# Padding the support staging buffer to the table's row stride, so that whole table rows are stored

A Trainium2 kernel in raw Bass, reviewed for correctness before it was run.

## The reference

~~~python
import numpy as np
import jax
import jax.numpy as jnp
def _softmax(x, axis=-1):
    return jax.nn.softmax(x, axis=axis)
def _gelu(x):
    return jax.nn.gelu(x, approximate=True)
def _silu(x):
    return jax.nn.silu(x)
def _sigmoid(x):
    return jax.nn.sigmoid(x)
def _layernorm(x, axis=-1, eps=1e-5):
    m = jnp.mean(x, axis=axis, keepdims=True)
    v = jnp.var(x, axis=axis, keepdims=True)
    return (x - m) / jnp.sqrt(v + eps)
def _scatter_add(tgt, idx, src, axis=0):
    return tgt.at[idx].add(src)
def _segment_sum(src, seg, n):
    return jax.ops.segment_sum(src, seg, n)
kernel_name = 'mk_adj_preln_d1_adj_256_ce24c2'
def setup_inputs(seed: int = 0):
    np.random.seed(seed)
    _w = jnp.asarray
    def _rec_inputs():
        import jax
        import jax.numpy as jnp
        _gk = jax.random.key(seed)
        x = -0.000929 + 1 * jax.random.normal(jax.random.fold_in(_gk, 1), (8192, 256), jnp.float32)
        _a = jax.random.bernoulli(jax.random.fold_in(_gk, 2), 0.000488281, (8192, 8192))
        adj = _a.astype(jnp.int32)
        return x, adj
    x, adj = _rec_inputs()
    def _L0_gnn_setup():
        import jax, jax.numpy as jnp
        import numpy as np
        N, IN_F, H, D = (4096, 256, 4, 64)
        NEG_SLOPE = 0.2
        key = jax.random.key(seed)
        ks = jax.random.split(key, 8)
        s_w = 1.0 / np.sqrt(H * D)
        s_u = 1.0
        return {'inputs': jax.random.normal(ks[0], (N, IN_F), jnp.float32), 'adj_mat': jax.random.randint(ks[1], (N, N), 0, 2, jnp.int32), 'weight': jax.random.normal(ks[2], (IN_F, H * D), jnp.float32) * s_w, 'weight_u': jax.random.normal(ks[3], (H, D, 1), jnp.float32) * s_u, 'weight_v': jax.random.normal(ks[4], (H, D, 1), jnp.float32) * s_u, 'bias': jax.random.normal(ks[5], (1, H * D), jnp.float32) * s_w, 'proj_w': jax.random.normal(ks[6], (H * D, IN_F), jnp.float32) * (1.0 / np.sqrt(IN_F)), 'proj_b': jax.random.normal(ks[7], (H * D,), jnp.float32) * (1.0 / np.sqrt(IN_F))}
    _L0_gnn_all = _L0_gnn_setup()
    _L0_gnn_in = {k: v for k, v in _L0_gnn_all.items() if k in ('weight', 'weight_u', 'weight_v', 'bias', 'proj_w', 'proj_b', )}
    del _L0_gnn_all
    return {
        "x": x,
        "adj": adj,
        "L0_gnn_weight": _L0_gnn_in["weight"],
        "L0_gnn_weight_u": _L0_gnn_in["weight_u"],
        "L0_gnn_weight_v": _L0_gnn_in["weight_v"],
        "L0_gnn_bias": _L0_gnn_in["bias"],
        "L0_gnn_proj_w": _L0_gnn_in["proj_w"],
        "L0_gnn_proj_b": _L0_gnn_in["proj_b"],
    }
def reference(x, adj, L0_gnn_weight, L0_gnn_weight_u, L0_gnn_weight_v, L0_gnn_bias, L0_gnn_proj_w, L0_gnn_proj_b):
    import jax
    import jax.numpy as jnp
    def _L0_gnn_ref(inputs, adj_mat, weight, weight_u, weight_v, bias, proj_w, proj_b):
        import jax, jax.numpy as jnp
        import numpy as np
        N, IN_F, H, D = (4096, 256, 4, 64)
        NEG_SLOPE = 0.2
        support = (inputs @ weight).reshape(-1, H, D).transpose(1, 0, 2)
        f1 = jnp.einsum('hnd,hd->hn', support, weight_u[..., 0])[:, None, :]
        f2 = jnp.einsum('hnd,hd->hn', support, weight_v[..., 0])[:, :, None]
        scores = jax.nn.leaky_relu(f1 + f2, NEG_SLOPE)
        masked = scores * adj_mat.astype(scores.dtype)
        mask = masked != 0
        neg_inf = jnp.asarray(-jnp.inf, masked.dtype)
        m = jnp.max(jnp.where(mask, masked, neg_inf), axis=2, keepdims=True)
        m = jnp.where(jnp.isfinite(m), m, jnp.zeros_like(m))
        e = jnp.where(mask, jnp.exp(masked - m), jnp.zeros_like(masked))
        denom = e.sum(axis=2, keepdims=True)
        attn = jnp.where(denom > 0, e / jnp.where(denom > 0, denom, 1.0), jnp.zeros_like(e))
        out = jnp.einsum('hnm,hmd->hnd', attn, support)
        out = out.transpose(1, 0, 2).reshape(-1, H * D)
        out = out + bias
        out = out + inputs @ proj_w.T + proj_b
        return out
    h = jnp.maximum(_layernorm(x, axis=-1), 0.0)
    x = x + _L0_gnn_ref(h, adj, L0_gnn_weight, L0_gnn_weight_u, L0_gnn_weight_v, L0_gnn_bias, L0_gnn_proj_w, L0_gnn_proj_b)
    return x
_drawn_inputs = setup_inputs
def setup_inputs(seed=0):
    import zlib
    import numpy as np
    out = dict(_drawn_inputs(seed))
    spreads = {}
    factors = {}
    for name, (base, spread) in spreads.items():
        noise = np.random.default_rng([zlib.crc32(name.encode()), seed]).standard_normal(out[name].shape)
        drawn = base * np.exp(spread * noise) if base else spread * noise
        out[name] = jnp.asarray(drawn.astype(out[name].dtype))
    for name, factor in factors.items():
        out[name] = (out[name] * factor).astype(out[name].dtype)
    return out
~~~

## The kernel before

This version passed the check below.

Parts that the change does not touch are left out, as marked.

~~~python
from contextlib import ExitStack
import concourse.bass as bass
from concourse import mybir
ALU = mybir.AluOpType
ACT = mybir.ActivationFunctionType
F32 = mybir.dt.float32
BF16 = mybir.dt.bfloat16
I32 = mybir.dt.int32
U32 = mybir.dt.uint32
AX_X = mybir.AxisListType.X
P = 128
SLOTS = 16
OWN = 5
SPILL = SLOTS - OWN
BLOCKS = OWN + 1
BITS = 8
LOAD = 4
UNITS = 4
HELD = 6
GS = 2
ALONE = 4
RING = 3
FIRST = 16
LAST = 16383
NEG = -1e30
SLOPE = 0.2
EPS = 1e-5
class Steps:
    def __init__(self, sem):
        self.sem, self.n = sem, 0
    def __call__(self, ins):
        ins.then_inc(self.sem, 1)
        self.n += 1
        return self.n
def gat_kernel(nc, x, adj, weight, weight_u, weight_v, bias, proj_wT, proj_b, out):
    N, D = x.shape
    H, HD = weight_u.shape[0], weight_u.shape[1]
    HF = H * HD
    KC = D // P
    TILES = N // P
    WORDS = N // BITS
    ROWS_STEP = P // BITS
    UT = BITS // UNITS
    BANKS = WORDS // 512
    CANDS = 64
    SEG = WORDS // (CANDS // 8)
    ROW = HF + H
    STRIDE = 272
    LOADS = TILES // LOAD
    assert 2 * N - 1 == LAST and LOADS == FIRST
    groups = [(t, GS) for t in range(0, TILES - ALONE, GS)] + [(t, 1) for t in range(TILES - ALONE, TILES)]
    G = len(groups)
    counts = [2, 1] * (G // 2 - 2) + [1] * (ALONE - 1)
    counts += [0] * (G + 2 - len(counts))
    assert sum(counts) == TILES - FIRST
    picks = [list(range(FIRST + sum(counts[:g]), FIRST + sum(counts[:g + 1]))) for g in range(G + 2)]
    for g in range(1, G):
        assert FIRST + sum(counts[:g]) >= groups[g][0] + groups[g][1]
    gathers = [sum(BLOCKS * groups[q][1] for q in range(g % RING, g + 1, RING)) for g in range(G)]
    R_OFF, R_ROW, R_F2, R_F1 = SLOTS, SLOTS + 1, SLOTS + 2, SLOTS + 2 + H
    REC = R_F1 + H
    SENT = R_F1 - OWN
    E_OFF, E_ROW, E_F2 = R_OFF - OWN, R_ROW - OWN, R_F2 - OWN
    with ExitStack() as ctx:
        def sb(name, shape, dt=F32):
            return ctx.enter_context(nc.sbuf_tensor(name, shape, dt))
        def ps(name, shape):
            return ctx.enter_context(nc.psum_tensor(name, shape, F32))
        def sem(name):
            return ctx.enter_context(nc.semaphore(name))
        table_dram = nc.dram_tensor("support_table", (N, STRIDE), F32, kind="Internal").ap()
        table = table_dram[:, 0:ROW]
        table_flat = table_dram.rearrange("n (d o) -> (n d) o", o=1)
        adj_raw = sb("adj_raw", [P, HELD, UT, WORDS], I32)
        base = sb("base", [P, TILES, HF])
        record = sb("record", [P, TILES, REC])
        seg_top = sb("seg_top", [P, CANDS // 8])
        spilled = sb("spilled", [P, TILES], BF16)
        out_tile = sb("out_tile", [P, 4, HF])
        WIDE = RING * GS * BLOCKS * ROW
        att = sb("att", [P, WIDE])
        gathered = att[:, :].rearrange("p (r b k c) -> p r b k c", r=RING, b=GS, k=BLOCKS)
        XN = 2 * LOAD * D
        x_in = att[:, 0:XN].rearrange("p (b i d) -> p b i d", b=2, i=LOAD)
        xhat = att[:, XN:2 * XN].rearrange("p (b i d) -> p b i d", b=2, i=LOAD)
        SN = 2 * 2 * LOAD * ROW
        stage = att[:, 2 * XN:2 * XN + SN].rearrange("p (b h i c) -> p b h i c", b=2, h=2, i=LOAD)
        assert 2 * XN + SN <= WIDE
        uv_tmp = out_tile[:].rearrange("p (q c) d -> p q c d", q=2)
        ident = sb("ident", [P, P])
        ones_f = sb("ones_f", [P, 1])
        ones_b = sb("ones_b", [P, 1], BF16)
        before = sb("before", [P, P], BF16)
        minus_mid = sb("minus_mid", [P, P], BF16)
        w_all = sb("w_all", [P, KC, 2, ROW])
        uv_row = sb("uv_row", [P, 2, HF])
        bias_row = sb("bias_row", [P, HF])
        projb_row = sb("projb_row", [P, HF])
        eps_col = sb("eps_col", [P, 1])
        pack_w = sb("pack_w", [P, BITS, P], BF16)
        pack_i = sb("pack_i", [P, 1], I32)
        pack_blk = sb("pack_blk", [P, ROWS_STEP])
        ones_row = sb("ones_row", [2, P], BF16)
        place = sb("place", [2, WORDS], BF16)
        place_hi = sb("place_hi", [2, WORDS], BF16)
        bit_mask = sb("bit_mask", [P, BITS], I32)
        bit_code = sb("bit_code", [P, BITS], I32)
        bit_ramp = sb("bit_ramp", [P, BITS], I32)
        bit_one = sb("bit_one", [P, BITS], I32)
        edge_odd = sb("edge_odd", [P, P])
        edge_at = sb("edge_at", [P, 1])
        slot_no = sb("slot_no", [P, SPILL])
        row_no = sb("row_no", [P, P])
        hT = sb("hT", [P, 2, KC * P])
        stats = sb("stats", [P, LOAD, 6])
        mean_var = sb("mean_var", [P, LOAD, 2])
        std = sb("std", [P, LOAD])
        rstd = sb("rstd", [P, LOAD])
        cand = sb("cand", [P, CANDS])
        cand_rest = sb("cand_rest", [P, CANDS])
        words = sb("words", [P, 2, SLOTS])
        words_i = sb("words_i", [P, 2 * SLOTS], I32)
        marks = sb("marks", [P, 2 * SLOTS, BITS], I32)
        codes_i = sb("codes_i", [P, 2 * SLOTS, BITS], I32)
        codes = sb("codes", [P, 2, SLOTS * BITS])
        codes_rest = sb("codes_rest", [P, SLOTS * BITS])
        held = sb("held", [P, GS, SPILL])
        slot_pen = sb("slot_pen", [P, RING, GS, SPILL])
        mid = sb("mid", [P, GS])
        reach = sb("reach", [P, GS])
        distance = sb("distance", [P, GS, P])
        onehot = sb("onehot", [P, 2, GS, P])
        onehotT = sb("onehotT", [P, 2, GS, P])
# ... lines 134 to 156 left out
        ps_words = [ps_words0, ps_two]
        ps_proj = [ps_agg, ps_two[:].rearrange("p (k e) -> p k e", k=2)]
        ps_t = [ps_list, ps_score]
        ps_row = ps_score[:, 0:GS * SPILL * H].rearrange("p (b k h) -> p b k h", b=GS, k=SPILL)
# ... lines 161 to 166 left out
        s_uv = sem("weight_uv_ready")
        s_pool_const = sem("pool_constants")
        s_dve_const = sem("dve_constants")
        s_x_in = [sem(f"x_in{b}") for b in range(2)]
# ... lines 171 to 195 left out
        s_idx_spill = sem("spill_indices_ready")
        s_gather = [sem(f"rows_gathered{b}") for b in range(RING)]
        s_score = sem("slot_scores_ready")
        s_row = sem("row_scores_ready")
        s_ref = sem("row_ref_ready")
        s_refe = sem("edge_ref_ready")
        s_shifted = sem("shifted_ready")
        s_exp = sem("exp_ready")
        s_weighted = sem("weighted_ready")
        s_agg = sem("aggregated")
        s_out = sem("out_ready")
        s_stored = [sem(f"out_stored{b}") for b in range(4)]
        s_check = sem("check_ready")
        s_missed = sem("missed_summed")
        s_flag = sem("flag_ready")
        s_gate_dve = sem("gate_dve")
        d_init = sem("dense_tile_ready")
        d_adj_in = sem("dense_adj_in")
        d_diag = sem("dense_f1_diagonal")
        d_f1 = sem("dense_f1_spread")
        d_chain = [sem("dense_max_chain"), sem("dense_sum_chain")]
        d_shift = sem("dense_shifted")
        d_exp = sem("dense_exp")
        d_expT = sem("dense_exp_transposed")
        d_expT_sb = sem("dense_exp_transposed_in_sbuf")
        d_sup_in = sem("dense_support_in")
        d_part = sem("dense_partial_product")
        d_acc = sem("dense_accumulated")
        d_tail = sem("dense_tail_chain")
        d_out = sem("dense_out_ready")
        d_stored = sem("dense_out_stored")
        adj_low = adj_raw[:].rearrange("p u s e -> p (u s e)").bitcast(mybir.dt.float8e4).rearrange(
            "p (u s e o) -> p u s e o", u=HELD, s=UT, o=4)[:, :, :, :, 0]
        dn_adj = adj_raw[:, 0:UNITS].rearrange("p u s e -> p (u s e)")
        dn_adjf = att[:, 0:P]
        dn_diag, dn_s, dn_zero, dn_e, dn_eT = (
            att[:, P + q * H * P:P + (q + 1) * H * P].rearrange("p (h m) -> p h m", h=H) for q in range(5))
        dn_rest = att[:, P + 5 * H * P:]
        dn_acc = dn_rest[:, 0:HF]
        dn_sup = dn_rest[:, HF:2 * HF]
        dn_max, dn_part, dn_ref, dn_den, dn_rden = (
            dn_rest[:, 2 * HF + q * H:2 * HF + (q + 1) * H] for q in range(5))
        dn_ones = dn_rest[:, 3 * HF:3 * HF + P]
        ps_f1 = ps_words0[:, 0:H * P].rearrange("p (h m) -> p h m", h=H)
        ps_eT = ps_words0[:, 512:512 + H * P].rearrange("p (h m) -> p h m", h=H)
        adj_v = adj.rearrange("(T u s n) (m e) -> T u (n m) s e", u=UNITS, s=UT, n=ROWS_STEP, m=BITS)
        x_v = x.rearrange("(g i p) d -> g p i d", i=LOAD, p=P)
        table_v = table.rearrange("(g i p) d -> g p i d", i=LOAD, p=P)
        out_v = out.rearrange("(t p) d -> t p d", p=P)
        adj_rows = adj.rearrange("(t p) m -> t p m", p=P)
        table_rows = table[:, 0:HF].rearrange("(t p) d -> t p d", p=P)
        POOL_CONSTS = 22
        W_LOADS = 2 * KC + 4
        block = ctx.enter_context(nc.Block())
        @block.sync
        def _(sp):
            def load_x(g):
                if g >= 2:
                    sp.wait_ge(s_xhat, LOAD * (g - 1))
                    sp.wait_ge(s_basev, LOAD * (g - 1))
                sp.dma_start(x_in[:, g % 2], x_v[g]).then_inc(s_x_in[g % 2], 16)
            def load_adj(t):
                for u in range(UNITS):
                    n = UNITS * t + u
                    if n >= HELD:
                        sp.wait_ge(s_adj_used, n - HELD + 1)
                    sp.dma_start(adj_raw[:, n % HELD], adj_v[t, u]).then_inc(s_adj_in[n % HELD], 16)
            load_x(0)
            for dst, src in ((uv_row[:, 0, :], weight_u.rearrange("h d o -> o (h d)")),
                             (uv_row[:, 1, :], weight_v.rearrange("h d o -> o (h d)")),
                             (bias_row[:, :], bias),
                             (projb_row[:, :], proj_b.rearrange("(o d) -> o d", o=1))):
                sp.dma_start(dst, src.to_broadcast([P, HF])).then_inc(s_w_in, 16)
            for c in range(KC):
                sp.dma_start(w_all[:, c, 0, 0:HF], proj_wT[c * P:(c + 1) * P, :]).then_inc(s_w_in, 16)
                sp.dma_start(w_all[:, c, 1, 0:HF], weight[c * P:(c + 1) * P, :]).then_inc(s_w_in, 16)
            load_adj(0)
            load_x(1)
            load_adj(1)
            for g in range(2, LOADS):
                load_adj(g)
                load_x(g)
            for t in range(LOADS, TILES):
                load_adj(t)
            for b in range(4):
                sp.wait_ge(s_stored[b], 16 * (TILES // 4))
            sp.wait_ge(s_flag, 1)
            with sp.If(sp.value_load(flag[0:1, 0:1], min_val=0, max_val=1) > 0):
                with sp.Fori(0, TILES) as i:
                    sp.wait_ge(d_init, i + 1)
                    sp.dma_start(dn_adj, adj_rows[i]).then_inc(d_adj_in, 16)
                    with sp.Fori(0, TILES) as c:
                        sp.wait_ge(d_acc, TILES * i + c + i + 1)
                        sp.dma_start(dn_sup, table_rows[c]).then_inc(d_sup_in, 16)
                    sp.wait_ge(d_out, i + 1)
                    sp.dma_start(out_v[i], out_tile[:, 0, :]).then_inc(d_stored, 16)
                sp.wait_ge(d_stored, 16 * TILES)
        @block.tensor
        def _(pe):
# ... lines 295 to 302 left out
            def project(t):
# ... lines 304 to 306 left out
                for half in range(2):
                    for c in range(KC):
                        mm = nc.tensor.matmul(ps_proj[t % 2][:, half, 0:ROW], hT[:, t % 2, c * P:(c + 1) * P],
                                              w_all[:, c, half, :], start=(c == 0), stop=(c == KC - 1))
                mm.then_inc(s_proj, 1)
# ... lines 312 to 319 left out
            def pack_unit(t, u):
# ... lines 321 to 327 left out
                mm.then_inc(s_adj_used, 1)
            pe.wait_ge(s_pool_const, POOL_CONSTS)
            pe.wait_ge(s_dve_const, 10)
            pack_places(0)
# ... lines 332 to 353 left out
            def edge_records(g):
# ... lines 355 to 357 left out
                for b in range(size):
                    mm = nc.tensor.matmul(ps_rec[:, b], onehot[:, g % 2, b], record[:, first + b, OWN:R_F1],
                                          start=True, stop=True)
                mm.then_inc(s_rec, 1)
# ... lines 362 to 372 left out
            def aggregate(g):
# ... lines 374 to 376 left out
                for b in range(size):
                    pe.wait_ge(s_weighted, first + b + 1)
                    for k in range(BLOCKS):
                        mm = nc.tensor.matmul(ps_agg[:, b, 0:ROW], ident[:] if k < OWN else onehotT[:, g % 2, b],
                                              gathered[:, g % RING, b, k], start=(k == 0), stop=(k == BLOCKS - 1))
                    mm.then_inc(s_agg, 1)
# ... lines 383 to 398 left out
                    edge_refs(g - 1)
                for t in new[1:]:
                    pack_places(t)
                    for u in range(UNITS):
                        pack_unit(t, u)
                if g + 1 < G:
                    offsets(g + 1)
                if g > 0:
                    aggregate(g - 1)
                if g == G:
                    pe.wait_ge(s_check, 1)
                    nc.tensor.matmul(ps_list[0:1, 0:1], missed[:, 2:3], ones_f[:], start=True, stop=True)
                    nc.tensor.matmul(ps_list[0:1, 64:64 + TILES], ones_b[:], spilled[:], start=True,
                                     stop=True).then_inc(s_missed, 1)
            pe.wait_ge(s_flag, 1)
            with pe.If(pe.value_load(flag[0:1, 0:1], min_val=0, max_val=1) > 0):
                def spread_f1(n):
                    pe.wait_ge(d_diag, n + 1)
                    nc.tensor.matmul(ps_f1, dn_ones, dn_diag, start=True, stop=True).then_inc(d_f1, 1)
                with pe.Fori(0, TILES) as i:
                    with pe.Fori(0, TILES) as c:
                        spread_f1(2 * TILES * i + c)
                    with pe.Fori(0, TILES) as c:
                        spread_f1(2 * TILES * i + TILES + c)
                        pe.wait_ge(d_exp, TILES * i + c + 1)
                        for h in range(H):
                            mm = nc.tensor.transpose(ps_eT[:, h, :], dn_e[:, h, :], ident[:])
                        mm.then_inc(d_expT, 1)
                        pe.wait_ge(d_sup_in, 16 * (TILES * i + c + 1))
                        pe.wait_ge(d_expT_sb, TILES * i + c + 1)
                        for h in range(H):
                            mm = nc.tensor.matmul(ps_agg[:, 0, h * HD:(h + 1) * HD], dn_eT[:, h, :],
                                                  dn_sup[:, h * HD:(h + 1) * HD], start=True, stop=True)
                        mm.then_inc(d_part, 1)
        @block.scalar
        def _(act):
            step = Steps(s_act)
            def deviation(g):
                act.wait_ge(s_stats, g + 1)
                nc.scalar.activation(std[:], mean_var[:, :, 1], ACT.Sqrt, bias=eps_col[:, 0:1]).then_inc(s_std, 1)
            def transposed(t):
                act.wait_ge(s_xT, t + 1)
                if t >= 2:
                    act.wait_ge(s_proj, t - 1)
                nc.scalar.activation(hT[:, t % 2, :], ps_t[t % 2][:, 0:KC * P], ACT.Relu).then_inc(s_hT, 1)
            def staged(t):
                act.wait_ge(s_proj, t + 1)
                nc.scalar.activation(stage[:, t // LOAD % 2, :, t % LOAD, :], ps_proj[t % 2][:, :, 0:ROW],
                                     ACT.Copy).then_inc(s_staged, 1)
            act.wait_ge(s_dve_const, 10)
            deviation(0)
            for g in range(LOADS):
                for q in range(LOAD + 1):
                    if q < LOAD:
                        transposed(LOAD * g + q)
                    if q == 1 and g >= 2:
                        act.wait_ge(s_based, LOAD * (g - 1))
                        act.wait_ge(s_rows_out[g % 2], 16 * (g // 2))
                    if q > 0:
                        staged(LOAD * g + q - 1)
                    if q == 2 and g + 1 < LOADS:
                        deviation(g + 1)
                act.wait_ge(s_staged, LOAD * (g + 1))
                act.dma_start(table_v[g], stage[:, g % 2, 1]).then_inc(s_rows_out[g % 2], 16)
            def clear(g):
                size = groups[g][1]
                if g >= RING:
                    last, n = groups[g - RING]
                    act.wait_ge(s_agg, last + n)
                nc.scalar.activation(gathered[:, g % RING, 0:size, :, HF:],
                                     row_no[:, 0:size * BLOCKS * H].rearrange("p (b k h) -> p b k h", b=size, k=BLOCKS),
                                     ACT.Copy, scale=0.0, bias=NEG).then_inc(s_cleared, 1)
            def distances(g):
                first, size = groups[g]
                act.wait_ge(s_spilled, g + 1)
                if g > 0:
                    act.wait_ge(s_onehot, g)
                nc.scalar.activation(reach[:, 0:size], spilled[:, first:first + size], ACT.Square, scale=0.5)
                nc.scalar.activation(slot_pen[:, g % RING, 0:size], held[:, 0:size], ACT.Copy, scale=-NEG,
                                     bias=NEG).then_inc(s_slot_pen, 1)
                act.wait_ge(s_offset, g + 1)
                n = step(nc.scalar.activation(mid[:, 0:size], ps_list[:, GS:GS + size], ACT.Copy))
                nc.scalar.activation(record[:, first:first + size, R_OFF], ps_list[:, 0:size],
                                     ACT.Copy).then_inc(s_filed, 1)
                act.wait_ge(s_act, n)
                for b in range(size):
                    last = nc.scalar.activation(distance[:, b], edge_odd[:], ACT.Square, scale=0.5,
                                                bias=mid[:, b:b + 1])
                last.then_inc(s_distance, 1)
            def record_edges(g):
                size = groups[g][1]
                act.wait_ge(s_rec, g + 1)
                if g >= 2:
                    act.wait_ge(s_score, g - 1)
                nc.scalar.activation(edge_rec[:, g % 2, 0:size], ps_rec[:, 0:size], ACT.Copy).then_inc(s_rec_sb, 1)
            def exponential(g):
                size = groups[g][1]
                act.wait_ge(s_shifted, g + 1)
                for b in range(size):
                    last = nc.scalar.activation(gathered[:, g % RING, b, :, HF:], shifted[:, b], ACT.Exp)
                last.then_inc(s_exp, 1)
            def store_out(g):
                first, size = groups[g]
                for t in range(first, first + size):
                    act.wait_ge(s_out, t + 1)
                    act.dma_start(out_v[t], out_tile[:, t % 4, :]).then_inc(s_stored[t % 4], 16)
            for b in range(2):
                act.wait_ge(s_rows_out[b], 16 * (LOADS // 2))
            act.wait_ge(s_xhat, TILES)
            act.wait_ge(s_xT, TILES)
            act.wait_ge(s_based, TILES)
            for g in range(RING):
                clear(g)
            distances(0)
            for g in range(G + 2):
                if g < G:
                    record_edges(g)
                if RING <= g + 1 < G:
                    clear(g + 1)
                if 0 < g <= G:
                    exponential(g - 1)
                if g >= 2:
                    store_out(g - 2)
                if g + 1 < G:
                    distances(g + 1)
            act.wait_ge(s_flag, 1)
            with act.If(act.value_load(flag[0:1, 0:1], min_val=0, max_val=1) > 0):
                with act.Fori(0, TILES * TILES) as n:
                    act.wait_ge(d_shift, n + 1)
                    nc.scalar.activation(dn_e, dn_s, ACT.Exp).then_inc(d_exp, 1)
                    act.wait_ge(d_expT, n + 1)
                    nc.scalar.activation(dn_eT, ps_eT, ACT.Copy).then_inc(d_expT_sb, 1)
        @block.gpsimd
        def _(pool):
            ramp = dict(allow_small_or_imprecise_dtypes=True)
            const = Steps(s_pool_const)
            const(pool.memset(pack_blk[:], 1.0))
            const(pool.iota(pack_i[:], [[0, 1]], base=0, channel_multiplier=1))
            const(pool.iota(place[:], [[0, WORDS // 256], [1, 256]], base=0, channel_multiplier=0, **ramp))
            const(pool.iota(place_hi[:], [[256, WORDS // 256], [0, 256]], base=0, channel_multiplier=0, **ramp))
            pool.wait_ge(s_pool_const, const.n)
            const(pool.affine_select(pack_blk[:], pack_blk[:], [[-BITS, ROWS_STEP]], ALU.is_ge, 0.0, base=0,
                                     channel_multiplier=1))
            const(pool.affine_select(place[:], place[:], [[0, WORDS]], ALU.is_ge, 0.0, base=0, channel_multiplier=-1))
            const(pool.affine_select(place_hi[:], place_hi[:], [[0, WORDS]], ALU.is_ge, 0.0, base=-1,
                                     channel_multiplier=1))
            pool.wait_ge(s_pool_const, const.n)
            const(pool.affine_select(pack_blk[:], pack_blk[:], [[BITS, ROWS_STEP]], ALU.is_ge, 0.0, base=BITS - 1,
                                     channel_multiplier=-1))
            const(pool.tensor_tensor(place[:], place[:], place_hi[:], ALU.add))
            const(pool.memset(ident[:], 0.0))
            const(pool.memset(before[:], 1.0))
            const(pool.iota(bit_ramp[:], [[1, BITS]], base=WORDS.bit_length() - 1, channel_multiplier=0))
            const(pool.iota(bit_code[:], [[-WORDS, BITS]], base=LAST, channel_multiplier=0))
            pool.wait_ge(s_pool_const, const.n)
            const(pool.affine_select(ident[:], ident[:], [[-1, P]], ALU.not_equal, 1.0, base=0, channel_multiplier=1))
            const(pool.affine_select(before[:], before[:], [[1, P]], ALU.is_gt, 0.0, base=0, channel_multiplier=-1))
            const(pool.iota(edge_odd[:], [[2, P]], base=1, channel_multiplier=0, **ramp))
            const(pool.iota(edge_at[:], [[0, 1]], base=0, channel_multiplier=1, **ramp))
            const(pool.iota(slot_no[:], [[1, SPILL]], base=0, channel_multiplier=0, **ramp))
            const(pool.iota(row_no[:], [[1, P]], base=1, channel_multiplier=0, **ramp))
            const(pool.iota(record[:, :, R_ROW], [[0, TILES]], base=1, channel_multiplier=1, **ramp))
            const(pool.memset(att[:, 2 * XN + SN:], 0.0))
            pool.wait_ge(s_w_in, 16 * W_LOADS)
            const(pool.tensor_tensor(bias_row[:], bias_row[:], projb_row[:], ALU.add))
            assert const.n == POOL_CONSTS
            pool.wait_ge(s_pool_const, POOL_CONSTS)
            for t in range(TILES):
                g, q = t // LOAD, t % LOAD
                if q == 0:
                    pool.wait_ge(s_x_in[g % 2], 16 * (g // 2 + 1))
                pool.tensor_tensor(base[:, t], x_in[:, g % 2, q, :], bias_row[:], ALU.add).then_inc(s_basev, 1)
                pool.wait_ge(s_staged, t + 1)
                pool.tensor_copy(record[:, t, R_F2:].rearrange("p (a h) -> p a h", a=2), stage[:, g % 2, :, q, HF:])
                pool.wait_ge(s_basev, t + 1)
                pool.tensor_tensor(base[:, t], base[:, t], stage[:, g % 2, 0, q, 0:HF], ALU.add).then_inc(s_based, 1)
            for b in range(2):
                pool.wait_ge(s_rows_out[b], 16 * (LOADS // 2))
            def gather(g, b, k):
                pool.indirect_dma_start(gathered[:, g % RING, b, k, :], None, table_flat,
                                        bass.IndirectOffsetOnAxis(idx[:, g % RING, b, k:k + 1], 0),
                                        bounds_check=N * STRIDE - 1, oob_is_err=False).then_inc(s_gather[g % RING], 16)
            def gather_own(g):
                pool.wait_ge(s_idx_own, g + 1)
                pool.wait_ge(s_cleared, g + 1)
                for b in range(groups[g][1]):
                    for k in range(OWN):
                        gather(g, b, k)
            def gather_spill(g):
                pool.wait_ge(s_idx_spill, g + 1)
                for b in range(groups[g][1]):
                    gather(g, b, OWN)
            for g in range(G):
                gather_own(g)
                gather_spill(g)
        @block.vector
        def _(dve):
            v = nc.vector
            step = Steps(s_dve)
            const = Steps(s_dve_const)
            def after(n):
                dve.wait_ge(s_dve, n)
            const(v.memset(eps_col[:], EPS))
            const(v.memset(ones_f[:], 1.0))
            const(v.memset(ones_b[:], 1.0))
            const(v.memset(ones_row[:], 1.0))
            const(v.memset(bit_one[:], 1))
            const(v.memset(pack_w[:], 0.0))
            const(v.memset(seg_top[:], 0.0))
            dve.wait_ge(s_pool_const, 14)
            dve.wait_ge(s_dve_const, 7)
            v.tensor_tensor(bit_mask[:], bit_one[:], bit_ramp[:], ALU.logical_shift_left)
            n = step(v.tensor_single_scalar(pack_i[:], pack_i[:], BITS - 1, ALU.bitwise_and))
            after(n)
            n = step(v.tensor_single_scalar(pack_i[:], pack_i[:], 127 + 9 + WORDS.bit_length() - 1, ALU.add))
            after(n)
            n = step(v.tensor_single_scalar(pack_i[:], pack_i[:], 23, ALU.logical_shift_left))
            after(n)
            for s in range(BITS):
                last = v.tensor_scalar(pack_w[:, s, s * ROWS_STEP:(s + 1) * ROWS_STEP], pack_blk[:],
                                       pack_i[:].bitcast(F32)[:, 0:1], None, ALU.mult)
            const(last)
            dve.wait_ge(s_pool_const, POOL_CONSTS)
            const(v.scalar_tensor_tensor(minus_mid[:], ident[:], -0.5, before[:], ALU.mult, ALU.subtract))
            dve.wait_ge(s_w_in, 16 * W_LOADS)
            for q in range(2):
                for c in range(KC):
                    v.tensor_tensor(uv_tmp[:, q, c], w_all[:, c, 1, 0:HF], uv_row[:, q, :],
                                    ALU.mult).then_inc(s_uv_mul, 1)
            dve.wait_ge(s_uv_mul, 2 * KC)
            for q in range(2):
                for c in range(KC):
                    v.tensor_reduce(w_all[:, c, 1 - q, HF:], uv_tmp[:, q, c].rearrange("p (h d) -> p h d", h=H), AX_X,
                                    ALU.add).then_inc(s_uv, 1)
            const(v.tensor_copy(missed[:, 3:4], ones_f[:]))
# ... lines 634 to 645 left out
            def split_words(first, size, n):
# ... lines 647 to 658 left out
                for b in range(size):
                    t = first + b
                    after(step(v.max(record[:, t, 0:8], codes[:, b])))
                    after(step(v.match_replace(codes_rest[:], record[:, t, 0:8], codes[:, b], 0.0)))
                    n = step(v.max(record[:, t, 8:16], codes_rest[:]))
                return n
            for g in range(LOADS):
# ... lines 666 to 683 left out
            def list_own(g):
                first, size = groups[g]
                after(picked)
                if g > 0:
                    dve.wait_ge(s_slot_pen, g)
                nbr = record[:, first:first + size, 0:SLOTS]
                n = step(v.tensor_single_scalar(held[:, 0:size], nbr[:, :, OWN:], 0.0, ALU.is_gt))
                if g >= RING:
                    dve.wait_ge(s_gather[g % RING], 16 * gathers[g - RING])
                v.tensor_scalar(idx[:, g % RING, 0:size, 0:OWN], nbr[:, :, 0:OWN], -float(STRIDE), float(STRIDE * LAST), ALU.mult,
                                ALU.add).then_inc(s_idx_own, 1)
                after(n)
# ... lines 696 to 704 left out
            def list_spill(g):
# ... lines 706 to 715 left out
                after(step(v.tensor_reduce(edge_nbr[:, 0:size], slot_nbr[:, 0:size], AX_X, ALU.add)))
                v.tensor_scalar(idx[:, g % RING, 0:size, OWN], edge_nbr[:, 0:size], -float(STRIDE), float(STRIDE * LAST), ALU.mult,
                                ALU.add).then_inc(s_idx_spill, 1)
                for b in range(size):
                    v.tensor_scalar(onehotT[:, g % 2, b], row_no[:], rec[:, b, E_ROW:E_ROW + 1], None, ALU.is_equal)
            def scores(g):
# ... lines 722 to 724 left out
                dve.wait_ge(s_gather[g % RING], 16 * gathers[g])
                f2 = record[:, first:first + size, R_F2:R_F1]
                v.tensor_tensor(sc[:, :, 0:OWN], rows[:, :, 0:OWN, HF:],
                                f2.unsqueeze(2).to_broadcast([P, size, OWN, H]), ALU.add)
                after(step(v.tensor_tensor(sc[:, :, OWN], rows[:, :, OWN, HF:],
                                           edge_rec[:, g % 2, 0:size, E_F2:], ALU.add)))
                flat = sc.rearrange("p b k h -> p (b k h)")
# ... lines 732 to 765 left out
            def weigh(g):
                dve.wait_ge(s_exp, g + 1)
                for b in range(groups[g][1]):
                    rows = gathered[:, g % RING, b]
                    r = rows[:, :, 0:HF].rearrange("p k (h d) -> p k h d", h=H)
                    v.tensor_tensor(r, r, rows[:, :, HF:].unsqueeze(3).to_broadcast([P, BLOCKS, H, HD]),
                                    ALU.mult).then_inc(s_weighted, 1)
            def output(g):
                first, size = groups[g]
                dve.wait_ge(s_agg, first + size)
                after(step(v.tensor_single_scalar(denom[:, 0:size], ps_agg[:, 0:size, HF:ROW], 0.5, ALU.max)))
                after(step(v.reciprocal(rdenom[:, 0:size], denom[:, 0:size])))
                for b in range(size):
# ... lines 779 to 788 left out
            for g in range(G + 2):
# ... lines 790 to 812 left out
                if g == G - 1:
                    after(picked)
                    v.tensor_reduce(missed[:, 0:1], record[:, :, SLOTS - 1], AX_X, ALU.max)
                    after(step(v.tensor_reduce(missed[:, 1:2], seg_top[:], AX_X, ALU.max)))
                    after(step(v.tensor_single_scalar(missed[:, 1:2], missed[:, 1:2], float(WORDS), ALU.is_ge)))
# ... lines 818 to 824 left out
            with dve.If(dve.value_load(flag[0:1, 0:1], min_val=0, max_val=1) > 0):
                LINKS = [8, 8]
                def dense_scores(i, c, second, link):
                    n = 2 * TILES * i + TILES * second + c
                    v.tensor_copy(dn_adjf, dn_adj[:, bass.ds(c * P, P)])
                    v.tensor_tensor(dn_diag, ident[:].unsqueeze(1).to_broadcast([P, H, P]),
                                    record[:, bass.ds(c, 1), R_F1:].rearrange("p o h -> p h o").to_broadcast([P, H, P]),
                                    ALU.mult).then_inc(d_diag, 1)
                    dve.wait_ge(d_f1, n + 1)
                    link(v.tensor_tensor(dn_s, ps_f1, record[:, bass.ds(i, 1), R_F2:R_F1].rearrange(
                        "p o h -> p h o").to_broadcast([P, H, P]), ALU.add))
                    link(v.scalar_tensor_tensor(dn_s, dn_s, SLOPE, dn_s, ALU.mult, ALU.max))
# ... lines 837 to 846 left out
                with dve.Fori(0, TILES) as i:
# ... lines 848 to 863 left out
                    with dve.Fori(0, TILES) as c:
# ... lines 865 to 872 left out
                        dve.wait_ge(d_part, at + 1)
                        link(v.tensor_tensor(dn_acc, dn_acc, ps_agg[:, 0, 0:HF], ALU.add))
                        assert n[0] == LINKS[1]
                        dve.sem_inc(d_acc)
# ... lines 877 to 886 left out
def kernel(x, adj, L0_gnn_weight, L0_gnn_weight_u, L0_gnn_weight_v, L0_gnn_bias, L0_gnn_proj_w, L0_gnn_proj_b):
# ... lines 888 to 896 left out
    for name, a in given.items():
        a = _np.ascontiguousarray(a)
        arrays[f"in_{name}"] = a
        args.append(nc.dram_tensor(f"in_{name}", a.shape, _mybir.dt.from_np(a.dtype), kind="ExternalInput").ap())
    out = nc.dram_tensor("out", tuple(x.shape), F32, kind="ExternalOutput").ap()
# ... lines 902 to 905 left out
~~~

## The change

The support table in DRAM has rows of `STRIDE` = 272 floats, of which only `ROW` = 260 carry data. The change gives the staging buffer the same 272-float rows, so that each store of four tiles writes whole rows and is contiguous on both the SBUF row and the DRAM row. The projection results still fill only `0:ROW`. GpSimd zeroes the padding of the half that goes to DRAM once at the start, and the first store waits for that constant.

~~~diff
--- before.py
+++ after.py
@@ -68,9 +68,8 @@
             return ctx.enter_context(nc.psum_tensor(name, shape, F32))
         def sem(name):
             return ctx.enter_context(nc.semaphore(name))
         table_dram = nc.dram_tensor("support_table", (N, STRIDE), F32, kind="Internal").ap()
-        table = table_dram[:, 0:ROW]
         table_flat = table_dram.rearrange("n (d o) -> (n d) o", o=1)
         adj_raw = sb("adj_raw", [P, HELD, UT, WORDS], I32)
         base = sb("base", [P, TILES, HF])
         record = sb("record", [P, TILES, REC])
@@ -82,9 +81,9 @@
         gathered = att[:, :].rearrange("p (r b k c) -> p r b k c", r=RING, b=GS, k=BLOCKS)
         XN = 2 * LOAD * D
         x_in = att[:, 0:XN].rearrange("p (b i d) -> p b i d", b=2, i=LOAD)
         xhat = att[:, XN:2 * XN].rearrange("p (b i d) -> p b i d", b=2, i=LOAD)
-        SN = 2 * 2 * LOAD * ROW
+        SN = 2 * 2 * LOAD * STRIDE
         stage = att[:, 2 * XN:2 * XN + SN].rearrange("p (b h i c) -> p b h i c", b=2, h=2, i=LOAD)
         assert 2 * XN + SN <= WIDE
         uv_tmp = out_tile[:].rearrange("p (q c) d -> p q c d", q=2)
         ident = sb("ident", [P, P])
@@ -239,13 +238,13 @@
         ps_f1 = ps_words0[:, 0:H * P].rearrange("p (h m) -> p h m", h=H)
         ps_eT = ps_words0[:, 512:512 + H * P].rearrange("p (h m) -> p h m", h=H)
         adj_v = adj.rearrange("(T u s n) (m e) -> T u (n m) s e", u=UNITS, s=UT, n=ROWS_STEP, m=BITS)
         x_v = x.rearrange("(g i p) d -> g p i d", i=LOAD, p=P)
-        table_v = table.rearrange("(g i p) d -> g p i d", i=LOAD, p=P)
+        table_v = table_dram.rearrange("(g i p) d -> g p i d", i=LOAD, p=P)
         out_v = out.rearrange("(t p) d -> t p d", p=P)
         adj_rows = adj.rearrange("(t p) m -> t p m", p=P)
-        table_rows = table[:, 0:HF].rearrange("(t p) d -> t p d", p=P)
-        POOL_CONSTS = 22
+        table_rows = table_dram[:, 0:HF].rearrange("(t p) d -> t p d", p=P)
+        POOL_CONSTS = 23
         W_LOADS = 2 * KC + 4
         block = ctx.enter_context(nc.Block())
         @block.sync
         def _(sp):
@@ -442,9 +441,9 @@
                     act.wait_ge(s_proj, t - 1)
                 nc.scalar.activation(hT[:, t % 2, :], ps_t[t % 2][:, 0:KC * P], ACT.Relu).then_inc(s_hT, 1)
             def staged(t):
                 act.wait_ge(s_proj, t + 1)
-                nc.scalar.activation(stage[:, t // LOAD % 2, :, t % LOAD, :], ps_proj[t % 2][:, :, 0:ROW],
+                nc.scalar.activation(stage[:, t // LOAD % 2, :, t % LOAD, 0:ROW], ps_proj[t % 2][:, :, 0:ROW],
                                      ACT.Copy).then_inc(s_staged, 1)
             act.wait_ge(s_dve_const, 10)
             deviation(0)
             for g in range(LOADS):
@@ -458,8 +457,10 @@
                         staged(LOAD * g + q - 1)
                     if q == 2 and g + 1 < LOADS:
                         deviation(g + 1)
                 act.wait_ge(s_staged, LOAD * (g + 1))
+                if g == 0:
+                    act.wait_ge(s_pool_const, POOL_CONSTS)
                 act.dma_start(table_v[g], stage[:, g % 2, 1]).then_inc(s_rows_out[g % 2], 16)
             def clear(g):
                 size = groups[g][1]
                 if g >= RING:
@@ -558,8 +559,9 @@
             const(pool.iota(slot_no[:], [[1, SPILL]], base=0, channel_multiplier=0, **ramp))
             const(pool.iota(row_no[:], [[1, P]], base=1, channel_multiplier=0, **ramp))
             const(pool.iota(record[:, :, R_ROW], [[0, TILES]], base=1, channel_multiplier=1, **ramp))
             const(pool.memset(att[:, 2 * XN + SN:], 0.0))
+            const(pool.memset(stage[:, :, 1, :, ROW:], 0.0))
             pool.wait_ge(s_w_in, 16 * W_LOADS)
             const(pool.tensor_tensor(bias_row[:], bias_row[:], projb_row[:], ALU.add))
             assert const.n == POOL_CONSTS
             pool.wait_ge(s_pool_const, POOL_CONSTS)
@@ -568,9 +570,9 @@
                 if q == 0:
                     pool.wait_ge(s_x_in[g % 2], 16 * (g // 2 + 1))
                 pool.tensor_tensor(base[:, t], x_in[:, g % 2, q, :], bias_row[:], ALU.add).then_inc(s_basev, 1)
                 pool.wait_ge(s_staged, t + 1)
-                pool.tensor_copy(record[:, t, R_F2:].rearrange("p (a h) -> p a h", a=2), stage[:, g % 2, :, q, HF:])
+                pool.tensor_copy(record[:, t, R_F2:].rearrange("p (a h) -> p a h", a=2), stage[:, g % 2, :, q, HF:ROW])
                 pool.wait_ge(s_basev, t + 1)
                 pool.tensor_tensor(base[:, t], base[:, t], stage[:, g % 2, 0, q, 0:HF], ALU.add).then_inc(s_based, 1)
             for b in range(2):
                 pool.wait_ge(s_rows_out[b], 16 * (LOADS // 2))
~~~

## The check

The check is the build for the chip, then a run in the instruction-level simulator with its race detector on. The run must end, and the outputs must be finite and agree with the reference within bounds. The ways it can end:

A. it passes
B. a data race: two accesses to the same memory (SBUF, PSUM or DRAM) that nothing orders, a PSUM bank conflict among them
C. a semaphore race: a wait that different increments can meet, or an increment or clear that is not ordered with a wait and can change what the wait sees
D. deadlock or hang: instructions wait on each other for ever, whether the build finds the cycle, the simulator stops, or the run times out
E. NaN or inf turns up in an output or on the way
F. wrong values: finite, but they differ from the reference by more than the check allows
G. a read of memory that was never written or still holds another tile's data, or an access out of bounds
H. the build refuses the kernel: no space, an operand or instruction that the hardware rules do not allow, or a check of the builder such as low-precision accumulation
I. the chip stops the program with an error

## The review, before the run

**Space and shapes.** `XN` = 2048 and `SN` = 2·2·4·272 = 4352, so `2 * XN + SN` = 8448, within `WIDE` = 3·2·6·260 = 9360. The store moves `[P, 4, 272]` on both sides. `staged` writes `[P, 2, 260]` from a matching PSUM view. The record copy reads `HF:ROW`, still 4 columns per half. `table_rows` keeps `0:HF` at pitch 272, and `table_flat` and its bounds check are unchanged.

**Constant counts.** The Pool constants were 22 and the added memset makes 23. `POOL_CONSTS` is 23 and the assert holds. The new memset is number 22, after the 14 that Vector waits for, so the early wait keeps its meaning.

**Ordering of the new padding.** Memset `stage[:, :, 1, :, ROW:]` and ScalarE's `0:ROW` writes touch disjoint bytes. The store reads both. It waits for `s_staged`, and at g == 0 for `s_pool_const` at 23; later stores follow in ScalarE program order. Pool reaches 23 after `s_w_in` alone, which does not depend on ScalarE, so there is no cycle. Stage reuse still waits on `s_based` and `s_rows_out`.

**The alias of `att`.** This place deserves the least trust. `x_in`, `xhat` and `stage` share `att` with `gathered`. A gather for an empty slot has index 272·16383, beyond `N*STRIDE-1`, and is skipped (`oob_is_err=False`). That slot's feature columns keep what `att` held before. `clear` writes only `HF:`, so columns 0:256 must already be finite, because `weigh` multiplies them by an exp of zero and 0·NaN is NaN.

Before the change, every byte of `att` had a writer. `x_in`, `xhat` and both halves of `stage` were filled completely, and `memset(att[:, 2 * XN + SN:], 0.0)` covered the tail. Now `stage` has 12 padding columns per row in both halves. The new memset covers half 1 only. No visible line writes `stage[:, :, 0, :, ROW:]`: `staged` stops at `ROW`, and the tail memset starts at 8448.

In numbers, half 0's holes lie at 4096 + 2176·b + 272·i + 260, 12 columns wide:
- b = 0: 4356, 4628, 4900, 5172.
- b = 1: 6532, 6804, 7076, 7348.

Gathered slots are 260 wide:
- 4356 is slot 16, columns 196–207, which is ring 1, b 0, k 4.
- 4628 is slot 17, columns 208–219, which is ring 1, b 0, k 5 (the spill block).
- 4900 and 5172 are ring 1, b 1, k 0 and k 1.
- The b = 1 holes are ring 2, b 0, k 1 to k 4.

All eight holes fall in feature columns, where `clear` does not reach.

Group 0 uses ring 0, columns 0–3119, which lie wholly in `x_in` and `xhat` and are safe. Group 1 is the first use of ring 1. Mean degree is 8192/2048 = 4, so about 63% of rows have at most 4 neighbours and leave own slot k = 4 empty. Their columns 196–207 are still the simulator's NaN fill.

`scores` reads only `HF:`, so it passes. `weigh(1)` then runs `v.tensor_tensor(r, r, ...)` over all 256 columns and produces NaN. `aggregate(1)` multiplies by `ident[:]`, whose zeros spread NaN to every partition of those output columns. The denominator columns stay clean, so the NaN goes through `output` into `out`.

The root cause is a read of unwritten memory, but it shows as a NaN in the arithmetic. Zeroing `stage[:, :, :, :, ROW:]` would close it.

Chances: A 4%, B 3%, C 1%, D 1%, E 77%, F 1%, G 12%, H 1%, I 0%.

Forecast: E

## The result

The version produced NaN or inf.

~~~text
NonfiniteError: att has 1656 nan elements, 0.84228515625%
~~~

## The repair

A later version passed the same check. Against the failing version:

~~~diff
--- before.py
+++ after.py
@@ -554,19 +554,19 @@
             pool.wait_ge(s_pool_const, const.n)
             const(pool.affine_select(ident[:], ident[:], [[-1, P]], ALU.not_equal, 1.0, base=0, channel_multiplier=1))
             const(pool.affine_select(before[:], before[:], [[1, P]], ALU.is_gt, 0.0, base=0, channel_multiplier=-1))
             const(pool.iota(edge_odd[:], [[2, P]], base=1, channel_multiplier=0, **ramp))
             const(pool.iota(edge_at[:], [[0, 1]], base=0, channel_multiplier=1, **ramp))
             const(pool.iota(slot_no[:], [[1, SPILL]], base=0, channel_multiplier=0, **ramp))
             const(pool.iota(row_no[:], [[1, P]], base=1, channel_multiplier=0, **ramp))
             const(pool.iota(record[:, :, R_ROW], [[0, TILES]], base=1, channel_multiplier=1, **ramp))
             const(pool.memset(att[:, 2 * XN + SN:], 0.0))
-            const(pool.memset(stage[:, :, 1, :, ROW:], 0.0))
+            const(pool.memset(stage[:, :, :, :, ROW:].rearrange("p b h i c -> p (b h i) c"), 0.0))
             pool.wait_ge(s_w_in, 16 * W_LOADS)
             const(pool.tensor_tensor(bias_row[:], bias_row[:], projb_row[:], ALU.add))
             assert const.n == POOL_CONSTS
             pool.wait_ge(s_pool_const, POOL_CONSTS)
             for t in range(TILES):
                 g, q = t // LOAD, t % LOAD
                 if q == 0:
                     pool.wait_ge(s_x_in[g % 2], 16 * (g // 2 + 1))
                 pool.tensor_tensor(base[:, t], x_in[:, g % 2, q, :], bias_row[:], ALU.add).then_inc(s_basev, 1)
~~~

## Why

**The fault.** `SN = 2 * 2 * LOAD * STRIDE` widens each staging row from 260 to 272 floats, in both halves. Two lines should account for the 12 added columns, and together they cover only half 1:

- `staged` now stops at `0:ROW`.
- `const(pool.memset(stage[:, :, 1, :, ROW:], 0.0))` zeroes the padding of the half that goes to DRAM.

Half 0 is never stored, so its padding looks dead. It is not dead, because `stage` is a view of `att`, and `gathered` is another view of the same bytes. The tail memset begins after `stage`, at 8448. In the lines printed, nothing writes `stage[:, :, 0, :, ROW:]` before the gathers, and a skipped gather does not write it either. In the old version the rows had no padding, and `staged` wrote the whole of each.

**Why those bytes are read.** An empty slot's offset is `STRIDE * LAST`. That exceeds `N * STRIDE - 1`, and `oob_is_err=False` makes the gather skip the slot. `clear` fills only columns `HF:` of the slot, so its 256 feature columns keep whatever `att` held. `weigh` then multiplies all of them in place. The scheme needs the old content to be finite, since the weight of zero does not erase a NaN.

**The arithmetic of the message.** The count and percentage give 1656 / 0.0084228515625 = 196608 elements. That is 128 · 6 · 256, exactly the operand `r` of `weigh` for one tile. The count is 12 · 138, which fits 138 empty slots, each with one 12-column hole.

Group 0 uses ring 0, columns 0 to 3119, inside `x_in` and `xhat`, where there are no holes. Group 1 is `(2, 2)` in ring 1. Its first tile has two holes:

- Column 4356 is slot 16, block k = 4, columns 196 to 207.
- Column 4628 is slot 17, the spill block, columns 208 to 219.

At a mean degree of 4, about 63% of rows, some 80 of 128, leave k = 4 empty. The spill block has many idle partitions as well, so 138 fits. The second tile of group 1 has its holes in k = 0 and k = 1, which are empty in about 2% and 9% of rows. That would give some 14 slots, far from 138. The first tile of group 1 is therefore the likely place.

**The repair.** The memset now takes `stage[:, :, :, :, ROW:]`, so both halves' padding is zero before Pool passes its wait for `POOL_CONSTS`. Pool issues every gather after that wait, and `weigh` follows through the gather and exp semaphores. An empty slot then contributes zero times a finite value. This is a cure: the missing initialisation is supplied, and no check is bypassed.

The `.rearrange("p b h i c -> p (b h i) c")` names the same bytes. It folds three dimensions into one, since consecutive rows lie 272 apart in all of them. The constant count stays at 23. The widened store, `POOL_CONSTS`, the g == 0 wait and the table views are not changed by the repair.

**Not settled.** The message names neither the instruction nor whether the NaN was counted in its input or its output. The multiply keeps NaN positions, so both give 1656. It is also not shown whether the un-rearranged five-dimension memset would have built.

## On a chip

It could do harm on a chip, but not surely: finite leftover bytes times a zero weight give zero, while leftover bit patterns that read as NaN or inf would give NaN, which the matmul with `ident` would spread to other rows. This rests on the code; nothing shown says what SBUF holds at kernel start on a chip.

## The review in hindsight

The review was right in cause and letter. The deciding step was to list the writers of `att` again after the row width changed: "The new memset covers half 1 only." It then mapped all eight holes into `gathered` slots and found them in feature columns, outside what `clear` covers.

Its first affected place, ring 1, b 0, blocks 4 and 5, agrees with the count of 138 twelve-column holes. It estimated only the k = 4 rows and not the spill block, so it did not predict the count, but that did not affect the forecast. It followed the NaN into `out`; the run reported it already in `att`, so the spread through `aggregate` is not shown by the run.

## What to carry to other kernels

When a buffer's rows gain padding, list every view of the same bytes and ask who reads the padding through each, not only through the view that motivated it. Padding that is never stored can still be read once the buffer is reused under another shape. A slot that a skipped gather leaves alone must hold finite bytes even if its weight is zero, because zero times NaN is NaN. When a tool gives a count and a percentage, divide them: the operand size can narrow down the instruction.
